# A change to a kernel

A Trainium2 kernel in raw Bass. Each change is traced through the code before it is run; then its result is given, and at the end why.

## The inputs

From the reference program:

~~~python
kernel_name = 'mk_conv_seq_d2_conv_nchw512_r2_78c13a'
~~~

The reference program's inputs, by name, type and shape:

~~~text
x: float32 [2, 256, 32, 32]
L0_conv_bn1_g: float32 [256]
L0_conv_bn1_b: float32 [256]
L0_conv_bn2_g: float32 [256]
L0_conv_bn2_b: float32 [256]
L0_conv_qw: float32 [8, 32, 32]
L0_conv_kw: float32 [8, 32, 32]
L0_conv_vw: float32 [8, 32, 32]
L0_conv_out_w: float32 [256, 256]
L0_conv_out_b: float32 [256]
L0_conv_off_dw_w: float32 [32, 1, 6, 6]
L0_conv_off_dw_b: float32 [32]
L0_conv_off_pw_w: float32 [2, 32]
L0_conv_cpb_w1: float32 [2, 64]
L0_conv_cpb_b1: float32 [64]
L0_conv_cpb_w2: float32 [64, 64]
L0_conv_cpb_b2: float32 [64]
L0_conv_cpb_w3: float32 [64, 1]
L0_conv_cpb_b3: float32 [1]
L0_conv_mlp_w1: float32 [1024, 256]
L0_conv_mlp_b1: float32 [1024]
L0_conv_mlp_w2: float32 [256, 1024]
L0_conv_mlp_b2: float32 [256]
L1_conv_W_qkv: float32 [256, 768]
L1_conv_b_qkv: float32 [768]
L1_conv_W_out: float32 [256, 256]
L1_conv_b_out: float32 [256]
~~~

## The kernel

This version passes the check below. Parts that the changes do not touch are left out, as marked.

~~~python
import concourse.bass as bass
from concourse import mybir
from contextlib import ExitStack
import numpy as np
P = 128
B, C, H, W = 2, 256, 32, 32
N = H * W
CT = C // P
T = B * CT
NH, D = 8, 32
G = B * NH
HP = P // D
KD = 8
J = KD * KD
FT = 4 * C // P
TAPS, STRIDE = 6, 4
PLANE = 35
CH = 64
HALF = N // 2
NK = N // P
BN_INV = 1.0 / float(np.sqrt(np.float32(1.0 + 1e-5)))
SCALE = D ** -0.5
CHUNKS, PAIRS = 8, 32
PIECE = 16
AHEADQ, AHEAD1 = 2, 8
HRING, H2RING, BURST, ZRING = 6, 12, 8, 3
Y_BANK = (0, 1, 4, 5, 0, 1, 4, 5)
PARTS_S = [0, 0, 1, 1, 0, 2]
PARTS_W = [0, 1, 0, 1, 2, 0]
NR = len(PARTS_S)
KROWS = 32 + 16 + NR + 3
Q_STACK, K_STACK = [0, 0, 1], [0, 1, 0]
ROWS = D * len(Q_STACK)
HEADS3, PRING, AHEAD_MAX = 3, 6, 14
TURN_LAG, PARTS = 2, 4
QUARTER = N // 4
PE_TAPS = 16
SHORT = (1, 4, 6)
QJ = J // 4
SLOTS = G * NK
VEC = {}
_at = 0
for _n, _w in [("bn1_g", 2), ("bn1_b", 2), ("bn2_g", 2), ("bn2_b", 2), ("out_b", 2), ("mlp_b2", 2), ("b_out", 2),
               ("mlp_b1", 8), ("dw_w", 36), ("dw_b", 1), ("cw1x", 1), ("cw1y", 1), ("cb1", 1), ("zero", 1), ("cb2", 1), ("cw3", 1), ("one_rows", 1), ("cb3", 1), ("pw", 2),
               ("bq", 2), ("bk", 2), ("bv", 2), ("px", 1), ("py", 8)]:
    VEC[_n] = (_at, _w)
    _at += _w
NVEC = _at
def build(nc, d, out):
    fp32, bf16, fp16, fp32r = mybir.dt.float32, mybir.dt.bfloat16, mybir.dt.float16, mybir.dt.float32r
    i32 = mybir.dt.int32
    ALU, ACT, AX = mybir.AluOpType, mybir.ActivationFunctionType, mybir.AxisListType
    ctx = ExitStack()
    with ctx:
        def sb(name, shape, dt=fp32):
            return ctx.enter_context(nc.sbuf_tensor(name, shape, dt))
        def sem(name):
            return ctx.enter_context(nc.semaphore(name))
        def dram(name, shape, dt):
            return nc.dram_tensor(name, shape, dt, kind="Internal").ap()
# ... lines 61 to 69 left out
        X = sb("X", [P, T, N])
        XN = sb("XN", [P, T, N])
# ... lines 72 to 94 left out
        S = sb("S", [P, G, CHUNKS, W], bf16)
        raw = sb("raw", [P, 2, J // 2 * W], fp32r)
        U = [late[:, 3 * N + HALF * i:3 * N + HALF * (i + 1)] for i in range(2)]
# ... lines 98 to 106 left out
        with ExitStack() as first_half:
            BT, m1, m2 = (first_half.enter_context(nc.sbuf_tensor(name, shape, fp32)) for name, shape in (
                ("BT", [P, G, HALF]), ("m1", [P, CT, 4 * C]), ("m2", [P, FT, C])))
            ring = first_half.enter_context(nc.sbuf_tensor("ring", [P, 6, N], fp32))
        xs2 = sb("xs2", [P, T, CT, 2, HALF], fp32r)
        m1lo, m2lo = sb("m1lo", [P, CT, 4 * C], fp32r), sb("m2lo", [P, FT, C], fp32r)
        h1h, h1l = sb("h1h", [P, 4, HALF], fp32r), sb("h1l", [P, 4, HALF], fp32r)
        qk3 = sb("qk3", [P, 2, N], fp32r)
        m1hi, m2hi = (x[:, :, :].rearrange("p a b -> p (a b)") for x in (h1h, h1l))
        m1hi, m2hi = m1hi.rearrange("p (t n) -> p t n", t=CT), m2hi.rearrange("p (f n) -> p f n", f=FT)
        hid_hi, hid_lo = (x[:, :, :].rearrange("p a (c n) -> p (a c) n", n=HALF) for x in (qk3, raw))
        diag = big[:, 4:7, :].rearrange("p a b -> p (a b)")[:, 0:PE_TAPS * P].rearrange("p (i n) -> p i n", n=P)
# ... lines 119 to 129 left out
        ao = big[:, 2:6, :]
        hm = big[:, 6:10, :].rearrange("p a b -> p (a b)").rearrange("p (f n) -> p f n", f=FT)
        spt = [BT[:, 4 + a, 0:HALF // 2].bitcast(bf16) for a in range(3)]
        ps = ctx.enter_context(nc.psum_tensor("ps", [P, 8 * 512], fp32))
        def bank(i, n=1):
            return ps[:, 512 * i:512 * (i + n)]
        z2 = [bank(2 * i, 2) for i in range(ZRING)]
        V1 = bank(6)
        zb = bank(7)
        def v(name, i=0, n=1):
            a = VEC[name][0] + i
            return vec[:, a:a + n]
        ld_vec, ld_bd, ld_w1, ld_late, ld_w2 = (sem(x) for x in ("ld_vec", "ld_bd", "ld_w1", "ld_late", "ld_w2"))
        ld_x = [sem(f"ld_x{b}") for b in range(B)]
# ... lines 144 to 156 left out
        q_copied, qk_ready = sem("q_copied"), sem("qk_ready")
        raw_in, u_ready, v_ready1, z1_added, h1_ready, z2_ready, h2_ready, l3_done = (
            sem(x) for x in ("raw_in", "u_ready", "v_ready1", "z1_added", "h1_ready", "z2_ready", "h2_ready", "l3_done"))
        sf_ready, sf_out, fold_ready, fold_saved, neg_ready = (
            sem(x) for x in ("sf_ready", "sf_out", "fold_ready", "fold_saved", "neg_ready"))
# ... lines 162 to 165 left out
        y_ready, x1_ready, xn2_ready, hid_ready, hid_saved, x2_ready = (
            sem(x) for x in ("y_ready", "x1_ready", "xn2_ready", "hid_ready", "hid_saved", "x2_ready"))
        p_ready, f_hi, f_lo = (sem(x) for x in ("p_ready", "f_hi", "f_lo"))
        parts_out = [sem(f"parts_out{i}") for i in range(PARTS)]
        rec_done, qw_scaled, kv_cleared = sem("rec_done"), sem("qw_scaled"), sem("kv_cleared")
        vv_ready, vv_saved = sem("vv_ready"), sem("vv_saved")
        rT_in = [sem(f"rT_in{i}") for i in range(2)]
        st_in = [sem(f"st_in{i}") for i in range(HEADS3)]
        whi_ready, wlo_ready, xhi_ready, xlo_ready = (sem(x) for x in ("whi_ready", "wlo_ready", "xhi_ready", "xlo_ready"))
        hhi_ready, hlo_ready, out_added = (sem(x) for x in ("hhi_ready", "hlo_ready", "out_added"))
        added, sums_done, half_ready = sem("added"), sem("sums_done"), sem("half_ready")
        tr_ready, m_hi, m_lo, m_in, ones_ready, bo_ready, bo_saved = (
            sem(x) for x in ("tr_ready", "m_hi", "m_lo", "m_in", "ones_ready", "bo_ready", "bo_saved"))
        sc_ready, mx_ready, st_ready, pr_ready, pv_done, o_done = (
            sem(x) for x in ("sc_ready", "mx_ready", "st_ready", "pr_ready", "pv_done", "o_done"))
        fin_ready, fin_saved, stored = (sem(x) for x in ("fin_ready", "fin_saved", "stored"))
        V = big[:, 0:4, :].rearrange("p a b -> p (a b)").rearrange("p (n j d) -> p n j d", j=NK, n=G)
        rT = XN
        part = [[x[:, 2 * i + a, :].bitcast(fp32r) for a in range(2)] for x in (XN, big[:, 4:8, :]) for i in range(2)]
        QS = [h1h[:, 2 * i:2 * i + 2, :].rearrange("p a b -> p (a b)") for i in range(2)] + [qk3[:, 0, :]]
        KS = [h1l[:, 2 * i:2 * i + 2, :].rearrange("p a b -> p (a b)") for i in range(2)] + [qk3[:, 1, :]]
        PT = [big[:, 4 + i, :] for i in range(PRING)]
        PSUMS = [big[:, 11, :], BT[:, 14:16, :].rearrange("p a b -> p (a b)")]
        OT = [big[:, 10, QUARTER * i:QUARTER * (i + 1)] for i in range(2)]
        orec = [big[:, 10, QUARTER * i:QUARTER * (i + 1)] for i in (2, 3)]
        out_v = out.rearrange("b (c p) n -> p b c n", p=P)
        x_v = d["x"].rearrange("b (c p) n -> p b c n", p=P)
        TURN = NK + TURN_LAG
        def turning(x):
            return TURN <= x < TURN + SLOTS and (x - TURN) % NK == 0
        def turned(x):
            return min(max((x - TURN) // NK + 1, 0), G)
        def along_pair(x):
            if x < AHEAD_MAX:
                return (x + turned(x)) % 2
            s = x - AHEAD_MAX
            return (4 * (s // 2) + 2 * (s % 2) + turned(x)) % 3
        def turn_pair(n):
            x = TURN + NK * n
            return x % 2 if x < AHEAD_MAX else (2 * (x - AHEAD_MAX) + n - 1) % 3
        def across_pair(s):
            return (4 * (s // 2) + 2 * (s % 2) + turned(s + AHEAD_MAX) - 1) % 3
        def plane_rows(t, first, n, a):
            at = 9 * t + first // STRIDE + (1 + a) // STRIDE
            return qpad[:, (1 + a) % STRIDE, at:at + n, :]
        def three_columns(rows):
            return rows[:, :, 0:27].rearrange("p i (b j) -> p i b j", b=3)[:, :, :, 0:KD]
        def last_column(rows):
            return rows[:, :, 27:27 + KD]
        def tap_plane(tap):
            ky, kx = divmod(tap, TAPS)
            at = (26, 0, 9, 18)[kx % STRIDE] + kx // STRIDE
            return qpad[:, ky % STRIDE, ky // STRIDE:ky // STRIDE + T * 9, at:at + KD]
        block = ctx.enter_context(nc.Block())
        @block.sync
        def _(sp):
# ... lines 222 to 242 left out
            def load_raw(g):
                for x in range(2):
                    sp.dma_start(raw[CH * x:CH * (x + 1), :, :].bitcast(fp32), sf[g][:, N * x:N * (x + 1)].partition_broadcast(CH)).then_inc(raw_in, 16)
            def send(a):
                sp.wait_ge(sparts_ready, a + 1)
                sp.dma_start(s_d[a].rearrange("r (k n) -> k r n", k=4), spt[a]).then_inc(s_out[a], 16)
            def place(r):
                sp.dma_start(S[r:r + 113:16, :, :, :].rearrange("p g a b -> p g (a b)"), sv[PARTS_S[r]]).then_inc(s_in, 16)
# ... lines 251 to 268 left out
            sp.wait_ge(k_ready, 1)
            for dst, src, n in ((outw, "out_wT", CT), (m1, "m1T", CT), (m2, "m2T", FT), (wqkv, "wqkv", CT), (wout, "wout", CT)):
                sp.dma_start(dst[:, :, :], d[src].rearrange("(t p) n -> p t n", p=P)).then_inc(ld_late, 16)
            for g in range(1, G):
# ... lines 273 to 275 left out
            def send_parts(n):
                which, t = n % 2, n // 2
                dst = (q_d, k_d)[which]
                for a, ready in enumerate((f_hi, f_lo)):
                    sp.wait_ge(ready, n + 1)
                    sp.dma_start(dst[a, P * t:P * (t + 1), :], part[n % PARTS][a].bitcast(fp32)).then_inc(parts_out[n % PARTS], 16)
            def load_keys(n):
                i = n % HEADS3
                for r in range(len(Q_STACK)):
                    sp.dma_start(KS[i][D * r:D * (r + 1), :].bitcast(fp32), k_d[K_STACK[r], D * n:D * (n + 1), :]).then_inc(st_in[i], 16)
            def move_max(n):
                sp.wait_ge(m_lo, n + 1)
                for a in range(2):
                    sp.dma_start(QS[n % HEADS3][ROWS + a:ROWS + a + 1, :].rearrange("o (t q) -> o t q", q=P).bitcast(fp32),
                                 mparts[:, a, :].bitcast(fp32)).then_inc(m_in, 16)
            def place_head(n):
                sp.wait_ge(o_done, n + 1)
                row, t = D * (n % HP), n // HP
                for c in range(4):
                    sp.dma_start(rT[row:row + D, t, QUARTER * c:QUARTER * (c + 1)], OT[n % 2][D * c:D * (c + 1), :]).then_inc(rT_in[n % 2], 16)
# ... lines 296 to 324 left out
        def _(pool):
# ... lines 326 to 359 left out
            def split_weights(n):
                pool.wait_ge(whi_ready, 2 * n + 2)
                src, hi, lo = ((m1, m1hi, m1lo), (m2, m2hi, m2lo))[n // 2]
                src, hi, lo = (x[:, :, :].rearrange("p a b -> p (a b)")[:, N * (n % 2):N * (n % 2 + 1)] for x in (src, hi, lo))
                pool.tensor_tensor(lo, src, hi.bitcast(fp32), ALU.subtract).then_inc(wlo_ready, 1)
# ... lines 365 to 376 left out
            pool.wait_ge(ones_ready, 1)
            pool.wait_ge(out_added, T * FT)
            for i in range(HEADS3):
                pool.tensor_copy(KS[i][ROWS:ROWS + 2, :], ones[ROWS:ROWS + 2, 0:1].to_broadcast((2, N))).then_inc(ones_ready, 1)
            pool.wait_ge(ones_ready, 1 + HEADS3)
            for j in range(SLOTS // 2):
                pool.wait_ge(pr_ready, 2 * j + 2)
                if j >= 2:
# ... lines 385 to 387 left out
        def _(act):
# ... lines 389 to 416 left out
            def piece(p, d):
                half = HALF // 4 * (p % 2)
                return raw[:, d, :].bitcast(fp32).rearrange("p (k n) -> p k n", k=4)[:, :, half:half + HALF // 4]
            def first_sums(p):
                act.wait_ge(raw_in, 32 * (p // 2 + 1))
                if p >= 2:
                    act.wait_ge(h1_ready, PIECE * (p - 1))
                act.activation(U[p % 2][:, :].rearrange("p (k n) -> p k n", k=4), piece(p, 0), ACT.Identity,
                               scale=v("cw1x")).then_inc(u_ready, 1)
                act.activation(V2[p % 2][:, :].rearrange("p (k n) -> p k n", k=4), piece(p, 1), ACT.Identity,
                               scale=v("cw1y"), bias=v("cb1")).then_inc(u_ready, 1)
            def first_bounds(p):
                if p > 0:
                    act.wait_ge(h1_ready, PIECE * p - 1)
                act.activation(V1.rearrange("p (k n) -> p k n", k=4), piece(p, 1), ACT.Identity, scale=neg[:, 0:1],
                               bias=neg[:, 1:2]).then_inc(v_ready1, 1)
# ... lines 433 to 445 left out
                act.activation(vs[J * i:J * (i + 1), :, :, D * i:D * (i + 1)],
                               bank(5)[J * i:J * (i + 1), :].rearrange("p (t c o) -> p t c o", t=T, c=2)[:, :, :, D * i:D * (i + 1)],
                               ACT.Identity).then_inc(v_saved, 1)
            def relu2(m):
                act.activation(h2[m % H2RING], z2[m % ZRING], ACT.Relu, bias=v("cb2") if m % 2 else 0.0).then_inc(h2_ready, 1)
            for m in range(PAIRS * G):
                act.wait_ge(z2_ready, m + 1)
                if m >= H2RING:
                    act.wait_ge(l3_done, (m - H2RING) // BURST + 1)
                relu2(m)
                if m // PIECE + 1 < 2 * G:
                    if m % PIECE == 9:
                        first_sums(m // PIECE + 1)
                        first_bounds(m // PIECE + 1)
            act.wait_ge(ld_late, 16 * 5)
            act.wait_ge(l3_done, PAIRS * G // BURST)
            for u in range(G + 2):
                if 2 <= u < 10:
                    n = u - 2
                    src, dst = ((m1, m1hi), (m2, m2hi))[n // 4]
                    src, dst = (x[:, :, :].rearrange("p a b -> p (a b)")[:, HALF * (n % 4):HALF * (n % 4 + 1)] for x in (src, dst))
                    act.activation(dst, src, ACT.Identity).then_inc(whi_ready, 1)
                if u < G:
                    act.wait_ge(shifted, u + 1)
                    act.activation(prob[u % 4], prob[u % 4], ACT.Exp).then_inc(exped, 1)
                if u >= 2:
                    e = u - 2
                    t, i = e // 4, e % 4
                    act.wait_ge(aT_ready, e + 1)
                    if i == 0 and t >= 2:
                        act.wait_ge(o_ready, t - 1)
                    act.activation(att[t % 2][:, :, :, P * i:P * (i + 1)], bank(2 + e % 2).rearrange("p (h c q) -> p h c q", h=2, c=2),
                                   ACT.Identity).then_inc(aT_saved, 1)
                    if i == 1 and t >= 1:
                        act.wait_ge(o_ready, t)
                        act.activation(ao[:, t - 1, :], bank(4 + 2 * ((t - 1) % 2), 2), ACT.Identity).then_inc(o_saved, 1)
            act.wait_ge(o_ready, T)
            act.activation(ao[:, T - 1, :], bank(4 + 2 * ((T - 1) % 2), 2), ACT.Identity).then_inc(o_saved, 1)
            for n in range(T):
                for ct in range(CT):
                    b, hf = n // 2, n % 2
                    act.wait_ge(x1_ready, CT * n + ct + 1)
                    for dst, done in ((xs2[:, n, ct, 0, :], xhi_ready), (XN[:, CT * b + ct, HALF * hf:HALF * (hf + 1)], xn2_ready)):
                        act.activation(dst, X[:, CT * b + ct, HALF * hf:HALF * (hf + 1)],
                                       ACT.Identity, scale=sc[:, CT + ct:CT + ct + 1], bias=v("bn2_b", ct)).then_inc(done, 1)
            for i in range(T * FT):
                f = i % FT
                act.wait_ge(hid_ready, i + 1)
                if i >= 4:
                    act.wait_ge(out_added, i - 3)
                act.activation(hid_hi[:, i % 4, :], bank(i % 4), ACT.Gelu, bias=v("mlp_b1", f)).then_inc(hhi_ready, 1)
                act.activation(hm[:, f, :], bank(i % 4), ACT.Gelu, bias=v("mlp_b1", f)).then_inc(hid_saved, 1)
            def load_queries(n):
                i = n % HEADS3
                for r in range(len(Q_STACK)):
                    act.dma_start(QS[i][D * r:D * (r + 1), :].bitcast(fp32), q_d[Q_STACK[r], D * n:D * (n + 1), :]).then_inc(st_in[i], 16)
            def save_value(n):
                b, jt = n // NK, n % NK
                act.wait_ge(vv_ready, n + 1)
                act.activation(V[:, NH * b:NH * (b + 1), jt, :], bank(4 + n % 4)[:, 0:C].rearrange("p (n d) -> p n d", d=D),
                               ACT.Identity).then_inc(vv_saved, 1)
            act.wait_ge(qw_scaled, 2)
            for n in range(2 * T):
                which, t = n % 2, n // 2
                act.wait_ge(p_ready, n + 1)
                if n >= PARTS:
                    act.wait_ge(f_lo, n - PARTS + 1)
                    act.wait_ge(parts_out[n % PARTS], 32 * (n // PARTS))
                act.activation(part[n % PARTS][0], bank(2 * (n % 2), 2), ACT.Identity, bias=v(("bq", "bk")[which], t % CT)).then_inc(f_hi, 1)
                save_value(n)
                if n == 3:
                    act.wait_ge(parts_out[0], 32)
                    for h in range(HEADS3):
                        load_queries(h)
            def max_high(n):
                act.wait_ge(tr_ready, n + 1)
                if n >= 1:
                    act.wait_ge(m_in, 32 * n)
                act.activation(mparts[:, 0, :], bank(2 * turn_pair(n))[0:NK, 0:P], ACT.Identity).then_inc(m_hi, 1)
            for n in range(NK, 2 * NK):
                save_value(n)
            max_high(0)
            for s in range(SLOTS):
                if turning(s + AHEAD_MAX):
                    max_high(turned(s + AHEAD_MAX) - 1)
                act.wait_ge(st_ready, s + 1)
                if s >= PRING:
                    act.wait_ge(pv_done, s - PRING + 1)
                    act.wait_ge(added, (s - PRING) // 2 + 1)
                if s % 2 == 0:
                    act.activation(PT[s % PRING][:, 0:HALF], bank(2 * across_pair(s)), ACT.Exp).then_inc(half_ready, 1)
                    act.activation(PT[s % PRING][:, HALF:N], bank(2 * across_pair(s) + 1), ACT.Exp).then_inc(pr_ready, 1)
                else:
                    act.activation(PT[s % PRING], bank(2 * across_pair(s), 2), ACT.Exp).then_inc(pr_ready, 1)
                if s % NK == NK - 1 and HEADS3 <= s // NK + 3 < G:
                    load_queries(s // NK + 3)
        @block.vector
        def _(dve):
            chain = [0]
            def link(ins):
                chain[0] += 1
                ins.then_inc(dve_chain, 1)
                dve.wait_ge(dve_chain, chain[0])
# ... lines 549 to 618 left out
            def bound1(m):
                c, w, hf = m % PAIRS // 4, m % 4 // 2, m % 2
                shape = (P, 2, HALF // W, W)
                r5 = "p (w y c q) -> p w y c q"
                u, b = (x.rearrange(r5, w=2, y=2, c=4)[:, w, :, c % 4, :] for x in (U[m // PIECE % 2][:, :], V1))
                dve.tensor_tensor(h1[m % HRING].rearrange("p (y a b) -> p y a b", y=2, b=W), u.unsqueeze(2).to_broadcast(shape),
                                  b[:, :, HALF // W * hf:HALF // W * (hf + 1)].unsqueeze(3).to_broadcast(shape), ALU.max).then_inc(h1_ready, 1)
            def relu1(m):
                dve.wait_ge(z1_added, m // 2 + 1)
                dve.tensor_scalar(h1[m % HRING], h1[m % HRING], 0.0, None, ALU.max).then_inc(h1_ready, 1)
            def save_bias(g):
                dve.wait_ge(l3_done, PAIRS // BURST * (g + 1))
                dve.tensor_scalar(BT[:, g, :], zb, v("cb3"), None, ALU.add).then_inc(bias_saved, 1)
            dve.sem_inc(bias_saved, 1)
            dve.wait_ge(kv_ready, 1)
            for m in range(PAIRS * G + AHEAD1):
                if m < PAIRS * G:
                    if m % PIECE == 0:
                        dve.wait_ge(u_ready, 2 * m // PIECE + 1)
# ... lines 638 to 640 left out
                    else:
                        if m >= HRING:
                            dve.wait_ge(z2_ready, m - HRING + 1)
                        bound1(m)
                g = (m - AHEAD1 + 1) // PAIRS - 1
                if 0 <= g < G - 1 and (m - AHEAD1 + 1) % PAIRS == 0:
                    save_bias(g)
            shape = (P, NK, J)
            for u in range(G + 1):
# ... lines 650 to 664 left out
                if u < G:
# ... lines 666 to 668 left out
                    dve.tensor_tensor(prob[u % 4].rearrange("p (i j) -> p i j", j=J), sim,
                                      smax[u % 2][:, :].unsqueeze(2).to_broadcast(shape), ALU.subtract).then_inc(shifted, 1)
            def split_x(r):
                n, ct = r // CT, r % CT
                b, hf = n // 2, n % 2
                dve.wait_ge(xhi_ready, r + 1)
                dve.wait_ge(xn2_ready, r + 1)
                dve.tensor_tensor(xs2[:, n, ct, 1, :], XN[:, CT * b + ct, HALF * hf:HALF * (hf + 1)],
                                  xs2[:, n, ct, 0, :].bitcast(fp32), ALU.subtract).then_inc(xlo_ready, 1)
            for n in range(T):
                b, hf = n // 2, n % 2
                for ct in range(CT):
                    r = CT * n + ct
                    xs = X[:, CT * b + ct, HALF * hf:HALF * (hf + 1)]
                    dve.wait_ge(y_ready, r + 1)
                    dve.scalar_tensor_tensor(xs, bank(Y_BANK[r]), v("out_b", ct), xs, ALU.add, ALU.add).then_inc(x1_ready, 1)
                    if r > 0:
                        split_x(r - 1)
            split_x(CT * T - 1)
            def finish_mlp(n):
                b, hf = n // 2, n % 2
                for ct in range(CT):
                    xs = X[:, CT * b + ct, HALF * hf:HALF * (hf + 1)]
                    dve.wait_ge(out_added, FT * (n + 1))
                    dve.scalar_tensor_tensor(xs, bank(4 + (CT * n + ct) % 4), v("mlp_b2", ct), xs, ALU.add, ALU.add).then_inc(x2_ready, 1)
            for i in range(T * FT):
                dve.wait_ge(hhi_ready, i + 1)
                dve.wait_ge(hid_saved, i + 1)
                dve.tensor_tensor(hid_lo[:, i % 4, :], hm[:, i % FT, :], hid_hi[:, i % 4, :].bitcast(fp32), ALU.subtract).then_inc(hlo_ready, 1)
                if i % FT == 1 and i > FT:
                    finish_mlp(i // FT - 1)
            dve.wait_ge(bo_ready, 1)
            dve.tensor_tensor(bo[:, :], bank(5)[:, 0:CT], v("b_out", 0, CT), ALU.add).then_inc(bo_saved, 1)
            finish_mlp(T - 1)
            def maxes(x):
                n, it = x // NK, x % NK
                dve.wait_ge(sc_ready, x + 1)
                if it == 0 and n >= HEADS3:
                    dve.wait_ge(tr_ready, n - HEADS3 + 1)
                dve.tensor_reduce(amax[n % HEADS3][:, it:it + 1], bank(2 * along_pair(x), 2), AX.X, ALU.max, negate=True).then_inc(mx_ready, 1)
            def max_low(n):
                dve.wait_ge(m_hi, n + 1)
                dve.tensor_tensor(mparts[:, 1, :], bank(2 * turn_pair(n))[0:NK, 0:P], mparts[:, 0, :].bitcast(fp32),
                                  ALU.subtract).then_inc(m_lo, 1)
            def invert(n, c):
                if c == 0:
                    dve.wait_ge(pv_done, NK * (n + 1))
                    dve.wait_ge(sums_done, NK // 2 * (n + 1))
                w = QUARTER // 4
                dve.reciprocal(orec[n % 2][:, w * c:w * (c + 1)],
                               bank(6 + n % 2)[:, QUARTER + w * c:QUARTER + w * (c + 1)]).then_inc(rec_done, 1)
            def divide(n):
                dve.wait_ge(rec_done, 4 * (n + 1))
                if n >= 2:
                    dve.wait_ge(rT_in[n % 2], 64 * (n // 2))
                dve.tensor_tensor(OT[n % 2], bank(6 + n % 2)[:, 0:QUARTER], orec[n % 2], ALU.mult).then_inc(o_done, 1)
            dve.wait_ge(qw_scaled, 2)
            for n in range(2 * T):
                which, t = n % 2, n // 2
                i = n % PARTS
                dve.wait_ge(f_hi, n + 1)
                dve.scalar_tensor_tensor(part[i][1], bank(2 * (n % 2), 2), v(("bq", "bk")[which], t % CT), part[i][0].bitcast(fp32),
                                         ALU.add, ALU.subtract).then_inc(f_lo, 1)
            for x in range(SLOTS + AHEAD_MAX + NK + TURN_LAG):
                if turning(x):
                    max_low(turned(x) - 1)
                if x < SLOTS:
                    maxes(x)
                n, c = (x - AHEAD_MAX - NK - 4) // NK, (x - AHEAD_MAX - NK - 4) % NK
                if 0 <= n < G and c < 4:
                    invert(n, c)
                elif 0 <= n < G and c == 4:
                    divide(n)
            for n in range(2 * T):
                b, ct, hf = n // 4, n // 2 % 2, n % 2
                xs = X[:, CT * b + ct, HALF * hf:HALF * (hf + 1)]
                dve.wait_ge(fin_ready, n + 1)
                dve.scalar_tensor_tensor(xs, bank(n % 4), bo[:, ct:ct + 1], xs, ALU.add, ALU.add).then_inc(fin_saved, 1)
        @block.tensor
        def _(pe):
            pe.wait_ge(ld_vec, 64)
            pe.wait_ge(ld_w2, 16 * 3)
# ... lines 751 to 791 left out
            for k in range(NK):
                pe.wait_ge(ws_ready, k + 1)
                for t in range(T):
                    for h in range(HP):
                        g = HP * t + h
                        last = pe.matmul(ps[D * h:D * (h + 1), 512 + J * t:512 + J * (t + 1)],
                                         xnT[:, t, P * k + D * h:P * k + D * (h + 1)], wsm[:, k, J * g:J * (g + 1)],
                                         start=(k == 0 and t == 0), stop=(k == NK - 1), skip_group_check=True)
            last.then_inc(kv_ready, 1)
            pe.wait_ge(kv_saved, 1)
# ... lines 802 to 809 left out
            def offset(m):
                g, c, w, hf = m // PAIRS, m % PAIRS // 4, m % 4 // 2, m % 2
                rows = HALF // W
                for y in range(2):
                    for x in range(2):
                        pe.matmul(z2[m % ZRING][CH * y:CH * (y + 1), HALF * x:HALF * (x + 1)],
                                  wl1[CH * x:CH * x + KROWS, 2 * w + y, :],
                                  S[CH * x:CH * x + KROWS, g, c, rows * hf:rows * (hf + 1)].unsqueeze(2).to_broadcast((KROWS, rows, W)),
                                  start=True, stop=False, skip_group_check=True)
            def layer2(m):
                for y in range(2):
                    for x in range(2):
                        last = pe.matmul(z2[m % ZRING][CH * y:CH * (y + 1), HALF * x:HALF * (x + 1)], w2[CH * x:CH * (x + 1), :],
                                         h1[m % HRING][CH * x:CH * (x + 1), HALF * y:HALF * (y + 1)],
                                         start=(m % 2 == 1), stop=True, skip_group_check=True)
                last.then_inc(z2_ready, 1)
            def layer3(m):
                a = 31 - 2 * (m % PAIRS // 2)
                for k in range(4):
                    last = pe.matmul(zb[32 * k:32 * (k + 1), :], w3s[:, a:a + 32],
                                     h2[(m + k // 2) % H2RING][:, HALF * (k % 2):HALF * (k % 2 + 1)],
                                     start=(m % PAIRS == 0), stop=(m % PAIRS == PAIRS - 2))
                return last
# ... lines 833 to 848 left out
            for m in range(PAIRS * G + AHEADQ):
# ... lines 850 to 860 left out
                if n > 0 and n % BURST == 0:
                    if n % PAIRS == BURST:
                        pe.wait_ge(bias_saved, n // PAIRS + 1)
                    if n == PAIRS * G:
                        pe.wait_ge(h2_ready, n - 1)
# ... lines 866 to 869 left out
                    for i in range(n - BURST, n, 2):
                        last = layer3(i)
                    last.then_inc(l3_done, 1)
            def values(t):
                pe.wait_ge(aT_saved, 4 * (t + 1))
                if t == 1:
                    pe.wait_ge(bias_saved, G + 1)
                if t >= 2:
                    pe.wait_ge(o_saved, t - 1)
                for hf in range(2):
                    for c in range(2):
                        a = 512 * (4 + 2 * (t % 2) + hf)
                        last = pe.matmul(ps[2 * D * c:2 * D * (c + 1), a:a + HALF], vs[:, t, c, :], att[t % 2][:, hf, c, :],
                                         start=True, stop=True)
                last.then_inc(o_ready, 1)
            def project(r):
                n, ct = r // CT, r % CT
                b, hf = n // 2, n % 2
                if r == 0:
                    pe.wait_ge(ld_late, 16 * 5)
                if r < 2:
                    pe.wait_ge(shifted, G - 1 + r)
                elif r >= 4:
                    pe.wait_ge(x1_ready, r - 3)
                pe.wait_ge(o_saved, 3 if r in (2, 3) else CT * (b + 1))
                for kt in range(CT):
                    last = pe.matmul(bank(Y_BANK[r]), outw[:, kt, P * ct:P * (ct + 1)], ao[:, CT * b + kt, HALF * hf:HALF * (hf + 1)],
                                     start=(kt == 0), stop=(kt == CT - 1))
                last.then_inc(y_ready, 1)
            for u in range(G):
                if u + 2 < G:
                    sims(u + 2)
                if u % 4 == 0 and u > 0:
                    values(u // 4 - 1)
                pe.wait_ge(normed, u + 1)
# ... lines 905 to 914 left out
            THREE = ((0, 0), (0, 1), (1, 0))
            def hidden(i):
                n, f = i // FT, i % FT
                if f == 0:
                    pe.wait_ge(xhi_ready, CT * (n + 1))
                    pe.wait_ge(xlo_ready, CT * (n + 1))
                if i < 2:
                    pe.wait_ge(x1_ready, 5 + i)
                elif i < 4:
                    pe.wait_ge(aT_saved, G + i - 3)
                else:
                    pe.wait_ge(hid_saved, i - 3)
                for kt in range(CT):
                    for a, b in THREE:
                        last = pe.matmul(bank(i % 4), (m1hi, m1lo)[a][:, kt, P * f:P * (f + 1)], xs2[:, n, kt, b, :],
                                         start=(kt == 0 and a + b == 0), stop=(kt == CT - 1 and a == 1))
                last.then_inc(hid_ready, 1)
            def mlp_out(i):
                n, f = i // FT, i % FT
                if f == 0 and n >= 2:
                    pe.wait_ge(x2_ready, CT * (n - 1))
                elif f == 0:
                    pe.wait_ge(x1_ready, CT * T)
                pe.wait_ge(hhi_ready, i + 1)
                pe.wait_ge(hlo_ready, i + 1)
                for ct in range(CT):
                    for a, b in THREE:
                        last = pe.matmul(bank(4 + (CT * n + ct) % 4), (m2hi, m2lo)[a][:, f, P * ct:P * (ct + 1)],
                                         (hid_hi, hid_lo)[b][:, i % 4, :],
                                         start=(f == 0 and a + b == 0), stop=(f == FT - 1 and a == 1))
                last.then_inc(out_added, 1)
            pe.wait_ge(wlo_ready, 4)
            wv = wqkv[:, :, :].rearrange("p t (k n) -> p t k n", k=3)
            for i in range(T * FT + 2):
                if i < T * FT:
                    hidden(i)
                if i == T * FT:
                    pe.wait_ge(x2_ready, CT * (T - 1))
                    for ct in range(CT):
                        for kt in range(CT):
                            last = pe.matmul(bank(5)[:, ct:ct + 1], wout[:, kt, P * ct:P * (ct + 1)], v("bv", kt), start=(kt == 0), stop=(kt == CT - 1))
                    last.then_inc(bo_ready, 1)
                if i >= 2:
                    mlp_out(i - 2)
            def project3(n):
                which, t = n % 2, n // 2
                b, mt = t // CT, t % CT
                pe.wait_ge(x2_ready, CT * CT * (b + 1))
                if n >= 2:
                    pe.wait_ge(f_lo, n - 1)
                for hf in range(2):
                    for kt in range(CT):
                        last = pe.matmul(bank(2 * (n % 2) + hf), wv[:, kt, which, P * mt:P * (mt + 1)],
                                         X[:, CT * b + kt, HALF * hf:HALF * (hf + 1)], start=(kt == 0), stop=(kt == CT - 1))
                last.then_inc(p_ready, 1)
            def value(n):
                b, jt = n // NK, n % NK
                if n == 1:
                    pe.wait_ge(bo_saved, 1)
                elif n == 2:
                    pe.wait_ge(x2_ready, CT * T)
                elif n >= 4:
                    pe.wait_ge(vv_saved, n - 3)
                for kt in range(CT):
                    last = pe.matmul(bank(4 + n % 4)[:, 0:C], X[:, CT * b + kt, P * jt:P * (jt + 1)], wv[:, kt, 2, :],
                                     start=(kt == 0), stop=(kt == CT - 1))
                last.then_inc(vv_ready, 1)
            def along(x):
                n, it = x // NK, x % NK
                if it == 0:
                    pe.wait_ge(st_in[n % HEADS3], 96 * (n // HEADS3 + 1))
                if 2 <= x < AHEAD_MAX and not turning(x - 1):
                    pe.wait_ge(mx_ready, x if turning(x) else x - 1)
                elif 2 <= x < AHEAD_MAX:
                    pe.wait_ge(m_lo, 1)
                elif x < 2:
                    pass
                elif turning(x):
                    pe.wait_ge(mx_ready, x)
                elif x == AHEAD_MAX:
                    pe.wait_ge(mx_ready, x - 1)
                elif x % 2 == 0:
                    pe.wait_ge(pr_ready, x - AHEAD_MAX)
                for hf in range(2):
                    if x > AHEAD_MAX and x % 2 == 1:
                        pe.wait_ge((half_ready, pr_ready)[hf], ((x - AHEAD_MAX + 1) // 2, x - AHEAD_MAX)[hf])
                    last = pe.matmul(bank(2 * along_pair(x) + hf), QS[n % HEADS3][0:ROWS, P * it:P * (it + 1)],
                                     KS[n % HEADS3][0:ROWS, HALF * hf:HALF * (hf + 1)], start=True, stop=True)
                last.then_inc(sc_ready, 1)
            def turn(n):
                pe.wait_ge(mx_ready, NK * (n + 1))
                if n < G - 1:
                    pe.wait_ge(mx_ready, TURN + NK * n - 1)
                else:
                    pe.wait_ge(pr_ready, TURN + NK * n - AHEAD_MAX - 2)
                pe.transpose(bank(2 * turn_pair(n))[0:NK, 0:P], amax[n % HEADS3][:, :], ident[:, :]).then_inc(tr_ready, 1)
            def across(s):
                n, kt = s // NK, s % NK
                if kt == 0:
                    pe.wait_ge(m_in, 32 * (n + 1))
                x = s + AHEAD_MAX
                if turning(x):
                    pe.wait_ge(pr_ready, s)
                elif turning(x - 1):
                    pe.wait_ge(m_lo, turned(x))
                elif s == 0:
                    pe.wait_ge(mx_ready, AHEAD_MAX)
                elif s > 1 and x - 1 <= SLOTS:
                    pe.wait_ge(mx_ready, x - 1)
                elif s > 1:
                    pe.wait_ge(pr_ready, s - 2)
                for hf in range(2):
                    last = pe.matmul(bank(2 * across_pair(s) + hf), KS[n % HEADS3][0:ROWS + 2, P * kt:P * (kt + 1)],
                                     QS[n % HEADS3][0:ROWS + 2, HALF * hf:HALF * (hf + 1)], start=True, stop=True)
                last.then_inc(st_ready, 1)
            def weigh(s):
                n, kt = s // NK, s % NK
                if kt == 0 and n >= 2:
                    pe.wait_ge(o_done, n - 1)
                pe.wait_ge(pr_ready, s + 1)
                for c in range(4):
                    last = pe.matmul(bank(6 + n % 2)[D * c:D * (c + 1), 0:QUARTER], V[:, n, kt, :],
                                     PT[s % PRING][:, QUARTER * c:QUARTER * (c + 1)],
                                     start=(kt == 0), stop=(kt == NK - 1), skip_group_check=True)
                last.then_inc(pv_done, 1)
            def sums(j):
                n = j // (NK // 2)
                pe.wait_ge(added, j + 1)
                for c in range(4):
                    last = pe.matmul(bank(6 + n % 2)[D * c:D * (c + 1), QUARTER:2 * QUARTER], ones[:, :],
                                     PSUMS[j % 2][:, QUARTER * c:QUARTER * (c + 1)],
                                     start=False, stop=(j % (NK // 2) == NK // 2 - 1), skip_group_check=True)
                last.then_inc(sums_done, 1)
            pe.wait_ge(qw_scaled, 2)
            pe.wait_ge(hid_saved, T * FT)
            for n in range(2 * T):
                project3(n)
                value(n)
            pe.wait_ge(f_lo, 2 * T)
            for x in range(AHEAD_MAX):
                if x < NK:
                    value(NK + x)
                if turning(x):
                    turn(0)
                along(x)
            pe.wait_ge(vv_saved, 2 * NK)
            pe.wait_ge(ones_ready, 1 + HEADS3)
            for r in range(SLOTS // 2 + 2):
                for s in (2 * r, 2 * r + 1):
                    x = s + AHEAD_MAX
                    if turning(x):
                        turn(turned(x) - 1)
                    if s < SLOTS:
                        across(s)
                    if x < SLOTS:
                        along(x)
                if 0 < r <= SLOTS // 2:
                    weigh(2 * r - 2)
                    weigh(2 * r - 1)
                if r >= 2:
                    sums(r - 2)
            pe.wait_ge(mx_ready, SLOTS)
            pe.wait_ge(pr_ready, SLOTS)
            for n in range(2 * T):
                b, ct, hf = n // 4, n // 2 % 2, n % 2
                if n % 4 == 0:
                    for i in range(2):
                        pe.wait_ge(rT_in[i], 32 * NH * (b + 1))
                if n >= 4:
                    pe.wait_ge(fin_saved, n - 3)
                for kt in range(CT):
                    last = pe.matmul(bank(n % 4), wout[:, kt, P * ct:P * (ct + 1)], rT[:, CT * b + kt, HALF * hf:HALF * (hf + 1)],
                                     start=(kt == 0), stop=(kt == CT - 1))
                last.then_inc(fin_ready, 1)
def kernel(**inputs):
# ... lines 1090 to 1095 left out
    def col(x):
        return x.reshape(-1, P).T
    def rep(x, n):
        return _np.tile(x, (n, 1))
    bqkv = a[L1 + "b_qkv"].reshape(NH, 3, D)
    part = _np.arange(P)
    vecs = _np.concatenate([
# ... lines 1103 to 1124 left out
    arrays = {
        "x": a["x"].reshape(B, C, N), "vecs": vecs, "ident": _np.eye(P, dtype=_np.float32),
        "gridj": _np.stack([_np.stack([j % KD, j // KD])[r // G, QJ * k:QJ * (k + 1)] for k in range(4) for r in range(2 * G)]).astype(_np.float32),
        "gridq": _np.tile(gq, (P, 1)),
# ... lines 1129 to 1131 left out
        "out_wT": a[L0 + "out_w"].T, "m1T": a[L0 + "mlp_w1"].T, "m2T": a[L0 + "mlp_w2"].T,
        "wqkv": a[L1 + "W_qkv"].reshape(C, NH, 3, D).transpose(0, 2, 1, 3).reshape(C, 3 * C), "wout": a[L1 + "W_out"],
    }
    arrays = {k: _np.ascontiguousarray(v) for k, v in arrays.items()}
    nc = _bacc.Bacc("TRN2", target_bir_lowering=False, num_devices=1)
    d = {k: nc.dram_tensor("in_" + k, v.shape, _mybir.dt.from_np(v.dtype), kind="ExternalInput").ap() for k, v in arrays.items()}
    out = nc.dram_tensor("out", (B, C, N), _mybir.dt.float32, kind="ExternalOutput").ap()
    build(nc, d, out)
    r = _run(nc, [{"in_" + k: v for k, v in arrays.items()}], core_ids=[0])
    return _np.asarray(r.results[0]["out"]).reshape(B, C, H, W)
~~~

## The check

Each version is built for the chip and then run in the instruction-level simulator with its race detector on. The run must end, and the outputs must be finite and agree with the reference within bounds. A version can fail by a data race, a semaphore race, a deadlock, NaN or inf, wrong values, a read of memory that it has not written, or a refusal by the build. The simulator fills memory that was never written with NaN and refuses most reads of bytes that still belong to an earlier tile. The race detector takes semaphore waits and drains, with what follows from them, as order. Queue order serves between TensorE's matmuls and transposes, except in the row-tile case below; on another engine it does not order a compute instruction's write after an earlier compute instruction's read, whatever the distance. It also counts as data races, when nothing orders them, two engines on one PSUM bank and 32-partition quadrant, reads included; two matmuls from different row tiles of one tiling mode into one bank and quadrant; and two Pool instructions in which different Q7 cores both read or both write the same 16 partitions, the cores being counted from each operand's start partition. A wait on an engine's compute instruction covers its earlier compute instructions. Most reads of SBUF or PSUM bytes last written under another tensor's name are refused, padding included.

## Change 1, to the kernel above

~~~diff
--- before.py
+++ after.py
@@ -32,6 +32,7 @@
 Q_STACK, K_STACK = [0, 0, 1], [0, 1, 0]
 ROWS = D * len(Q_STACK)
 HEADS3, PRING, AHEAD_MAX = 3, 6, 14
+EARLY = 6
 TURN_LAG, PARTS = 2, 4
 QUARTER = N // 4
 PE_TAPS = 16
@@ -196,6 +197,8 @@
         def turned(x):
             return min(max((x - TURN) // NK + 1, 0), G)
         def along_pair(x):
+            if x < EARLY:
+                return 2
             if x < AHEAD_MAX:
                 return (x + turned(x)) % 2
             s = x - AHEAD_MAX
@@ -458,10 +461,10 @@
                         first_sums(m // PIECE + 1)
                         first_bounds(m // PIECE + 1)
             act.wait_ge(ld_late, 16 * 5)
-            act.wait_ge(l3_done, PAIRS * G // BURST)
             for u in range(G + 2):
                 if 2 <= u < 10:
                     n = u - 2
+                    act.wait_ge(l3_done, PAIRS * G // BURST)
                     src, dst = ((m1, m1hi), (m2, m2hi))[n // 4]
                     src, dst = (x[:, :, :].rearrange("p a b -> p (a b)")[:, HALF * (n % 4):HALF * (n % 4 + 1)] for x in (src, dst))
                     act.activation(dst, src, ACT.Identity).then_inc(whi_ready, 1)
@@ -481,15 +484,18 @@
                         act.activation(ao[:, t - 1, :], bank(4 + 2 * ((t - 1) % 2), 2), ACT.Identity).then_inc(o_saved, 1)
             act.wait_ge(o_ready, T)
             act.activation(ao[:, T - 1, :], bank(4 + 2 * ((T - 1) % 2), 2), ACT.Identity).then_inc(o_saved, 1)
-            for n in range(T):
+            def normed_x(n):
                 for ct in range(CT):
                     b, hf = n // 2, n % 2
                     act.wait_ge(x1_ready, CT * n + ct + 1)
                     for dst, done in ((xs2[:, n, ct, 0, :], xhi_ready), (XN[:, CT * b + ct, HALF * hf:HALF * (hf + 1)], xn2_ready)):
                         act.activation(dst, X[:, CT * b + ct, HALF * hf:HALF * (hf + 1)],
                                        ACT.Identity, scale=sc[:, CT + ct:CT + ct + 1], bias=v("bn2_b", ct)).then_inc(done, 1)
+            normed_x(0)
             for i in range(T * FT):
                 f = i % FT
+                if f == 2 and i // FT < T - 1:
+                    normed_x(i // FT + 1)
                 act.wait_ge(hid_ready, i + 1)
                 if i >= 4:
                     act.wait_ge(out_added, i - 3)
@@ -502,7 +508,7 @@
             def save_value(n):
                 b, jt = n // NK, n % NK
                 act.wait_ge(vv_ready, n + 1)
-                act.activation(V[:, NH * b:NH * (b + 1), jt, :], bank(4 + n % 4)[:, 0:C].rearrange("p (n d) -> p n d", d=D),
+                act.activation(V[:, NH * b:NH * (b + 1), jt, :], bank(6 + n % 2)[:, 0:C].rearrange("p (n d) -> p n d", d=D),
                                ACT.Identity).then_inc(vv_saved, 1)
             act.wait_ge(qw_scaled, 2)
             for n in range(2 * T):
@@ -524,7 +530,8 @@
                 act.activation(mparts[:, 0, :], bank(2 * turn_pair(n))[0:NK, 0:P], ACT.Identity).then_inc(m_hi, 1)
             for n in range(NK, 2 * NK):
                 save_value(n)
-            max_high(0)
+                if turning(n - NK + EARLY):
+                    max_high(0)
             for s in range(SLOTS):
                 if turning(s + AHEAD_MAX):
                     max_high(turned(s + AHEAD_MAX) - 1)
@@ -682,9 +689,8 @@
                     xs = X[:, CT * b + ct, HALF * hf:HALF * (hf + 1)]
                     dve.wait_ge(y_ready, r + 1)
                     dve.scalar_tensor_tensor(xs, bank(Y_BANK[r]), v("out_b", ct), xs, ALU.add, ALU.add).then_inc(x1_ready, 1)
-                    if r > 0:
-                        split_x(r - 1)
-            split_x(CT * T - 1)
+                    if r in (2, 3):
+                        split_x(r - 2)
             def finish_mlp(n):
                 b, hf = n // 2, n % 2
                 for ct in range(CT):
@@ -692,6 +698,9 @@
                     dve.wait_ge(out_added, FT * (n + 1))
                     dve.scalar_tensor_tensor(xs, bank(4 + (CT * n + ct) % 4), v("mlp_b2", ct), xs, ALU.add, ALU.add).then_inc(x2_ready, 1)
             for i in range(T * FT):
+                if i % FT == 3 and i // FT < T - 1:
+                    for ct in range(CT):
+                        split_x(CT * (i // FT + 1) + ct)
                 dve.wait_ge(hhi_ready, i + 1)
                 dve.wait_ge(hid_saved, i + 1)
                 dve.tensor_tensor(hid_lo[:, i % 4, :], hm[:, i % FT, :], hid_hi[:, i % 4, :].bitcast(fp32), ALU.subtract).then_inc(hlo_ready, 1)
@@ -726,13 +735,16 @@
             for n in range(2 * T):
                 which, t = n % 2, n // 2
                 i = n % PARTS
+                for x in range(2 * (n - 2 * T) + EARLY, 2 * (n - 2 * T) + EARLY + 2):
+                    if x >= 0:
+                        maxes(x)
                 dve.wait_ge(f_hi, n + 1)
                 dve.scalar_tensor_tensor(part[i][1], bank(2 * (n % 2), 2), v(("bq", "bk")[which], t % CT), part[i][0].bitcast(fp32),
                                          ALU.add, ALU.subtract).then_inc(f_lo, 1)
             for x in range(SLOTS + AHEAD_MAX + NK + TURN_LAG):
                 if turning(x):
                     max_low(turned(x) - 1)
-                if x < SLOTS:
+                if EARLY <= x < SLOTS:
                     maxes(x)
                 n, c = (x - AHEAD_MAX - NK - 4) // NK, (x - AHEAD_MAX - NK - 4) % NK
                 if 0 <= n < G and c < 4:
@@ -962,33 +974,41 @@
                 pe.wait_ge(x2_ready, CT * CT * (b + 1))
                 if n >= 2:
                     pe.wait_ge(f_lo, n - 1)
+                early = 2 * (n - 2 * T) + EARLY
                 for hf in range(2):
                     for kt in range(CT):
                         last = pe.matmul(bank(2 * (n % 2) + hf), wv[:, kt, which, P * mt:P * (mt + 1)],
                                          X[:, CT * b + kt, HALF * hf:HALF * (hf + 1)], start=(kt == 0), stop=(kt == CT - 1))
+                    if hf == 0 and early >= 0:
+                        along(early)
                 last.then_inc(p_ready, 1)
+                value(n)
+                if early >= 0:
+                    along(early + 1)
             def value(n):
                 b, jt = n // NK, n % NK
-                if n == 1:
-                    pe.wait_ge(bo_saved, 1)
-                elif n == 2:
+                if n == 0:
                     pe.wait_ge(x2_ready, CT * T)
-                elif n >= 4:
-                    pe.wait_ge(vv_saved, n - 3)
+                elif n >= 2:
+                    pe.wait_ge(vv_saved, n - 1)
                 for kt in range(CT):
-                    last = pe.matmul(bank(4 + n % 4)[:, 0:C], X[:, CT * b + kt, P * jt:P * (jt + 1)], wv[:, kt, 2, :],
+                    last = pe.matmul(bank(6 + n % 2)[:, 0:C], X[:, CT * b + kt, P * jt:P * (jt + 1)], wv[:, kt, 2, :],
                                      start=(kt == 0), stop=(kt == CT - 1))
                 last.then_inc(vv_ready, 1)
             def along(x):
                 n, it = x // NK, x % NK
                 if it == 0:
                     pe.wait_ge(st_in[n % HEADS3], 96 * (n // HEADS3 + 1))
-                if 2 <= x < AHEAD_MAX and not turning(x - 1):
+                if x == 0:
+                    pe.wait_ge(bo_saved, 1)
+                elif x < EARLY:
+                    pe.wait_ge(mx_ready, x)
+                elif x < EARLY + 2:
+                    pe.wait_ge(f_lo, 2 * T - (x == EARLY))
+                elif x < AHEAD_MAX and not turning(x - 1):
                     pe.wait_ge(mx_ready, x if turning(x) else x - 1)
-                elif 2 <= x < AHEAD_MAX:
+                elif x < AHEAD_MAX:
                     pe.wait_ge(m_lo, 1)
-                elif x < 2:
-                    pass
                 elif turning(x):
                     pe.wait_ge(mx_ready, x)
                 elif x == AHEAD_MAX:
@@ -1049,11 +1069,8 @@
             pe.wait_ge(hid_saved, T * FT)
             for n in range(2 * T):
                 project3(n)
-                value(n)
-            pe.wait_ge(f_lo, 2 * T)
-            for x in range(AHEAD_MAX):
-                if x < NK:
-                    value(NK + x)
+            for x in range(EARLY, AHEAD_MAX):
+                value(NK + x - EARLY)
                 if turning(x):
                     turn(0)
                 along(x)
~~~

### Trace

1. The hunks, in order.
- `EARLY = 6`, and `along_pair(x)` returns 2 (banks 4,5) for x below 6.
- ACT: the full `l3_done` wait moves from before the `u` loop to inside `2 <= u < 10`.
- ACT: `normed_x(0)` comes before the MLP loop, and `normed_x(1..3)` come at i = 2, 10, 18. These touch X, XN, xs2, `xhi_ready` and `xn2_ready`.
- ACT: `save_value` reads bank 6 + n%2. `max_high(0)` moves into the second value loop.
- DVE: `split_x(0)` and `split_x(1)` come at r = 2, 3, and the others at i = 3, 11, 19.
- DVE: `maxes(0..5)` move into the part loop, and the later loop starts at `EARLY`.
- PE: `project3` contains `along` and `value`. The value banks and waits change, as do the early `along` waits and the final prologue loop.

2. ACT `l3_done`. Does anything at u = 0, 1 need the removed wait? At these trips ACT waits `shifted` and runs Exp in place on `prob[u % 4]`. DVE wrote those bytes and `shifted` orders that write. Even if prob lies over an older buffer, Exp touches only what DVE already replaced. At u = 2 the first new operand is m1hi, inside h1h, and the wait stands directly before it. The `aT_saved` branch also begins at u = 2, after the wait. Closed.

3. Can splitting `normed_x` starve the MLP?
- `hidden(0)` needs `xhi_ready` 2 and `xlo_ready` 2. ACT `normed_x(0)` waits `x1_ready` 1 and 2, which DVE gives at r = 0, 1.
- DVE `split_x(0)` at r = 2 waits `xhi_ready` 1, and `split_x(1)` at r = 3 waits 2. No cycle.
- `hidden(8)` needs 4 of each. ACT gives xhi 3, 4 at i = 2, before its `hid_ready` 3 wait. DVE gives xlo 3, 4 at i = 3. Both need only early hidden results, and PE issues `hidden(8)` after `mlp_out(5)`.
- The last group is ACT i = 18, DVE i = 19, `hidden(24)`. The totals reach 8, so all rows are split once: 0,1, then 2,3, 4,5, 6,7.

4. Does the delayed read of X meet the residual update? `finish_mlp(0)` runs at DVE i = 9, `finish_mlp(1)` at 17, `finish_mlp(2)` at 25, `finish_mlp(3)` after the loop. `normed_x(1)` reads group 1 at ACT i = 2, and DVE has already waited on later `hhi_ready` values before i = 17. `normed_x(2)` at i = 10 precedes 25, and `normed_x(3)` at i = 18 precedes the end. So every read sees x1 and not x2. XN is next overwritten by `part[0]`; that ACT write waits `p_ready`, whose PE side waited `x2_ready`, after all DVE splits. For xs2, the new writes follow `x1_ready`, after the DVE softmax loop; group n is read only by `split_x`, which waits `xhi_ready`, and by `hidden` calls that wait its counters.

5. Value banks 6 and 7. `mlp_out` used 4 + (2n+ct)%4: group 2 used 4,5 and group 3 used 6,7. `value(0)` waits `x2_ready` 8, so the DVE reads of 6 and 7 are over. `value(1)` follows on PE and inherits that. For n = 2, `vv_saved` 1 frees bank 6; for n = 5, 4 frees bank 7 (value 3); for n = 15, 14 frees value 13. ACT and PE use the same n%2 formula. `weigh(0)` and `weigh(8)` take banks 6 and 7 only after `vv_saved` 16.

6. Early scores in banks 4,5. `early = 2n - 10`: n = 5 gives 0,1; n = 6 gives 2,3; n = 7 gives 4,5. At `along(0)`, bank 5 last held bo, closed by `bo_saved` 1. Bank 4 was last read in `finish_mlp(2)`, and PE waited `x2_ready` 6 before the bo matmuls. Each later x waits `mx_ready` x, so single buffering is covered.

7. Do PE, DVE and ACT block each other here?
- DVE n = 5 runs `maxes(0)` (sc 1), `maxes(1)` (sc 2), then `f_hi` 6. PE n = 5 waits `f_lo` 4, runs hf 0, `along(0)`, hf 1, p 6, `value(5)` (vv 4), `along(1)` (mx 1). vv 4 comes at ACT n = 3.
- PE n = 6 waits `f_lo` 5, `along(2)` waits mx 2, both already producible; `value(6)` needs vv 5 from ACT n = 4; `along(3)` needs mx 3.
- PE n = 7 waits `f_lo` 6, then mx 4, vv 6, mx 5. DVE n = 7 takes sc 5, 6, then `f_hi` 8. No cycle. The part group interrupted after hf 0 is finished in its bank and hf 1 uses another.

8. Are the head 0 operands available? `st_in[0]` must reach 96. ACT issues three query loads at n = 3, after `parts_out[0]` reaches 32. Head 0 rows are in part t = 0. The SP calls of `load_keys` are left out. If they came only after `send_parts(5)`, `along(0)` would wait for ever; the printed lines do not show that, and the diff leaves SP alone.

9. The remaining prologue.
- `along(6)` uses banks 0,1 and waits `f_lo` 7 (part 6). `along(7)` uses 2,3 and waits `f_lo` 8. `along(8)` waits mx 7, `along(9)` mx 8.
- `turn(0)` at x = 10 uses pair 0, last `along(8)`: mx 9 covers it. `along(10)` on pair 1 waits mx 10. `along(11)` on pair 0 waits `m_lo` 1, which follows `m_hi`. `along(12)` waits mx 11, `along(13)` mx 12.
- Values are 8 to 15, once each. At x = 10 `value(12)` precedes `turn(0)`, and ACT saves value 12, then runs `max_high(0)`, as `turning(12 - 8 + 6)` holds. `value(14)` needs vv 13, the mx 8, 9 feeding the turn are earlier, so the order closes.

10. Hand-over to the steady loop. `across(0)` uses pair 0 and waits mx 14. `along(14)` uses pair 1 with mx 13. `across(1)` uses pair 2 with no wait of its own: its last occupant is now `along(5)`, read by `maxes(5)`, already covered by mx 14. The ACT value reads no longer concern banks 4,5. DVE covers x = 0..5 once and 6..127 once, so later counts keep their meaning.

11. The same instructions compute the same sums on legal operands, and no SBUF tensor is added. The riskiest new access is `along(0)` in banks 4,5 amid `project3(5)`, closed by `bo_saved` 1 and the earlier `x2_ready` 6. The residual doubt is the unprinted SP placement of `load_keys`, plus the unprinted storage of amax and mparts. The forecast is a pass.

Verdict before the run: it passes the check (chance of passing: 80 in 100).

### Result

The version passed the check. It also gave the right result on a Trainium2 chip.

## Why change 1 passed

A near version deadlocked:

~~~text
DeadlockException: Deadlock detected!
simulate(): machine quiescent with 57 timeline(s) still parked — deadlock:
  core 0 I-12744: parked on SemWait { wait: SyncWait { sync_type: semaphore, id: 208, ant_name: Some("m_lo"), wait_mode: sem_ge_imm, wait_value: Some(1), wait_reg: None }, receive_overhead_ns: 29 }
  core 0 I-1315: parked on SemWait { wait: SyncWait { sync_type: semaphore, id: 216, ant_name: Some("pr_ready"), wait_mode: sem_ge_imm, wait_value: Some(2), wait_reg: None }, receive_overhead_ns: 35 }
[cut]
~~~

From that version to this one:

~~~diff
--- before.py
+++ after.py
@@ -531,5 +531,6 @@
             for n in range(NK, 2 * NK):
                 save_value(n)
-            max_high(0)
+                if turning(n - NK + EARLY):
+                    max_high(0)
             for s in range(SLOTS):
                 if turning(s + AHEAD_MAX):
~~~

The most fragile place is the transpose of head 0's maxima inside the prologue. `TURN` is 10, so at x = 10 the TensorE queue holds `value(12)`, `turn(0)`, `along(10)`. At x = 11 it holds `value(13)` and then `along(11)`, which waits `m_lo` 1. Only `max_low(0)` gives that, after `m_hi` from ScalarE's `max_high(0)`. The line `if turning(n - NK + EARLY):` is true at n = 12, so `max_high(0)` runs right after `save_value(12)` and needs no value beyond 12.

The near version put `max_high(0)` after `save_value(15)`, which needs `vv_ready` 16. Values 14 and 15 are issued after `along(11)`, so ScalarE stops at `vv_ready` 15, VectorE at `m_hi` 1 and TensorE at `m_lo` 1. The message's `m_lo` wait for 1 is likely `along(11)`. Its `pr_ready` wait for 2 is likely Pool's j = 0 trip, a consequence. The message does not name the engines.

In the kernel before the change, `value(NK + x)` issued values 8 to 15 at x = 0 to 7, before the turn, so the late `max_high(0)` was safe. The deciding rule comes from the code: each engine meets its waits in queue order, so an increment must not sit behind a wait that needs it.

The trace in hindsight. Step 9 decided it: it placed `max_high(0)` after value 12 by `turning(12 - 8 + 6)` and saw that `value(12)` precedes `turn(0)`. It did not spell out that `along(11)` stands before `value(14)`, which is what the near version ran into. Step 11 instead named `along(0)` as the riskiest access; its two closing waits recount correctly. 

Step 8 rested on the left-out calls of `load_keys`. The pass settles that doubt for this program: the head 0 keys do not wait for part 5, which `along(0)` holds up. Step 11's doubt about the storage of amax and mparts is settled for the checker by the pass; the chip run shows only a right result.

To carry over. When work is moved later in one engine's queue, check that no consumer engine must finish all of it before an increment that the first engine awaits in the middle. Here, list the value projections issued before the `m_lo` wait against the saves placed before `max_high(0)`.
